# A change to a kernel

A Trainium2 kernel in raw Bass. Each change is traced through the code before it is run; then its result is given, and at the end why.

## The inputs

The reference program's inputs, by name, type and shape:

~~~text
L0_attn_x: float32 [16, 256, 128]
L0_attn_Wq: float32 [1024, 128]
L0_attn_Wk: float32 [256, 128]
L0_attn_Wv: float32 [256, 128]
L0_attn_Wo: float32 [128, 1024]
L0_attn_qA: float32 [8, 128]
L0_attn_qB: float32 [1024, 8]
L0_attn_kA: float32 [8, 128]
L0_attn_kB: float32 [256, 8]
L0_attn_vA: float32 [8, 128]
L0_attn_vB: float32 [256, 8]
L0_attn_oA: float32 [8, 1024]
L0_attn_oB: float32 [128, 8]
L0_ffn_router_w: float32 [8, 128]
L0_ffn_router_b: float32 [8]
L0_ffn_lang_w: float32 [4, 128]
L0_ffn_lang_b: float32 [4]
L0_ffn_w1: float32 [8, 128, 512]
L0_ffn_b1: float32 [8, 512]
L0_ffn_w2: float32 [8, 512, 128]
L0_ffn_b2: float32 [8, 128]
L1_attn_W_qkv: float32 [128, 384]
L1_attn_b_qkv: float32 [384]
L1_attn_W_out: float32 [128, 128]
L1_attn_b_out: float32 [128]
L1_ffn_gw: float32 [128, 32]
L1_ffn_gb: float32 [32]
L1_ffn_w1: float32 [32, 128, 64]
L1_ffn_b1: float32 [32, 64]
L1_ffn_w3: float32 [32, 128, 64]
L1_ffn_b3: float32 [32, 64]
L1_ffn_w2: float32 [32, 64, 128]
L1_ffn_b2: float32 [32, 128]
L1_ffn_sw1: float32 [128, 128]
L1_ffn_sb1: float32 [128]
L1_ffn_sw3: float32 [128, 128]
L1_ffn_sb3: float32 [128]
L1_ffn_sw2: float32 [128, 128]
L1_ffn_sb2: float32 [128]
~~~

## The kernel

This version passes the check below. Parts that the changes do not touch are left out, as marked.

~~~python
from contextlib import ExitStack
import numpy as np
import concourse.bass as bass
from concourse import mybir
F32 = mybir.dt.float32
F32R = mybir.dt.float32r
U32 = mybir.dt.uint32
I32 = mybir.dt.int32
ACT = mybir.ActivationFunctionType
ALU = mybir.AluOpType
AX_X = mybir.AxisListType.X
P = 128
NB, S, D = 16, 256, 128
T = S // P
NQ, NKV, HD = 16, 4, 64
# ... lines 16 to 20 left out
NH1, HD1, PAD1 = 16, 8, 32
G1 = NH1 * PAD1 // P
# ... lines 23 to 25 left out
NQKV0 = (NQ + 2 * NKV) * HD
# ... lines 27 to 44 left out
def transformer_layers(nc, a, out):
    with ExitStack() as ctx:
# ... lines 47 to 49 left out
        wo0 = sb("wo0", [P, NQ // 2, D])
# ... lines 51 to 63 left out
        ident = sb("ident", [P, P])
# ... lines 65 to 72 left out
        q_stk = sb("q_stk", [P, T, NQ, 2 * HD])
        k_stk = sb("k_stk", [P, T, NKV, 2, 2 * HD])
        v0 = sb("v0", [P, T, NKV, HD])
        qT = sb("qT", [P, NQ, S], F32R)
        kT = sb("kT", [P, NKV, 2, S], F32R)
# ... lines 78 to 91 left out
        gate_t = q_stk[:, :, :, :].rearrange("p t h d -> p (t h d)")[:, 0:12 * T * E1]            .rearrange("p (k t n) -> p k t n", k=12, t=T)
        cwT = sb("cwT", [P, S], F32R)
        ra, rb, ro = (prob[:, n, :, :].rearrange("p t s -> p (t s)") for n in range(3))
        spread = qT[:, :, :].rearrange("p h s -> p (h s)")[:, NQ * S - (C1 - 1) * P:]
        k_flat = k_stk[:, :, :, :, :].rearrange("p t h a c -> p (t h a c)")
        q_stk1 = k_flat[:, 0:T * NH1 * PAD1].rearrange("p (t h c) -> p t h c", t=T, h=NH1)
        k_stk1 = k_flat[:, T * NH1 * PAD1:].rearrange("p (t h c) -> p t h c", t=T, h=NH1)
# ... lines 99 to 101 left out
        lora_a = probT[0:RANK].rearrange("p c k s -> p (c k s)")[:, 0:3 * D + NQ * HD]
        lora_b = k_flat[0:RANK, 0:NQKV0 + D]
        stage = q_stk[:, :, :, :].rearrange("p t h d -> p (t h d)")
        stage3 = prob[:, :, :, :].rearrange("p c t s -> p (c t s)")
        bank = [ctx.enter_context(nc.psum_tensor(f"bank{i}", [P, 512], F32)) for i in range(8)]
# ... lines 107 to 130 left out
        xT_ready = [signal(f"xT_ready{s}") for s in range(4)]
# ... lines 132 to 137 left out
        stacked0 = signal("stacked0")
        qkv1_psum = signal("qkv1_psum")
        qkv1_ready = signal("qkv1_ready")
# ... lines 141 to 145 left out
        head_turned = signal("head_turned")
        head_turned_out = signal("head_turned_out")
# ... lines 148 to 162 left out
        route_in0 = signal("route_in0")
# ... lines 164 to 183 left out
        loads = [(lora_a, a["lora_a"]), (lora_b, a["lora_b"])] + [(dst[:], a[name]) for dst, name in (
            (wroute0, "wroute0"), (wgate1, "wgate1"), (b1_0, "b1_0"), (b13, "b13"), (w2_0, "w2_0"),
            (w2_1, "w2_1"), (wo1, "wo1"), (rope, "rope"), (ident, "ident"), (iota, "iota"))]
# ... lines 187 to 191 left out
        with nc.Block(no_gpsimd_drain=True) as block:
            @block.sync
            def _(sp):
                sp.dma_start(stage3[:, 0:NQKV0], a["wqkv0"]).then_inc(wqkv0_loaded, 16)
                for n, (_, _, src, st) in enumerate(splits):
# ... lines 197 to 200 left out
            def _(act):
                for dst, src in loads:
                    act.dma_start(dst, src).then_inc(w_loaded, 16)
# ... lines 204 to 218 left out
            def _(pe):
# ... lines 220 to 229 left out
                for j in range(NQ // 2):
# ... lines 231 to 235 left out
            def _(dve):
# ... lines 237 to 252 left out
                for n, (high, low, src, st) in enumerate(splits):
# ... lines 254 to 262 left out
        def one_turn(x_on, y_on, q_on, x_next=None, y_of=None):
            heads = [(0, h) for h in range(NQ) if x_on] + [(1, h) for h in range(NH1) if y_on]
            first1 = NQ if x_on else 0
            def s_bank(h):
                return bank[(0, 1, 7)[h % 3]]
            with nc.Block(no_gpsimd_drain=True) as block:
# ... lines 269 to 284 left out
                def _(pe):
                    def turn_xn(s, dst):
                        for t in range(T):
                            pe.wait_ge(normed[s], t + 1)
                            tr = pe.transpose(dst[:, t * P:(t + 1) * P], xn[:, t, :], ident[:, :])
                        tr.then_inc(xT_psum[s], 1)
                    def three(dst, lh, ll, rh, rl):
                        pe.matmul(dst, lh, rl, start=True, stop=False)
                        pe.matmul(dst, ll, rh, start=False, stop=False)
                        return pe.matmul(dst, lh, rh, start=False, stop=True)
                    def fill(blocks):
                        for j, block_in in enumerate(blocks):
                            tr = pe.transpose(bank[6][:, j * P:(j + 1) * P], block_in, ident[:, :])
                        return tr
                    def fill_q0(n):
                        if n >= 1:
                            pe.wait_ge(turned_out, n)
                        fill([q_stk[:, t, 2 * n + 2 + j, :] for j in range(2) for t in range(T)]).then_inc(turned, 1)
# ... lines 303 to 312 left out
                    def scores0(h, dst):
                        if h >= 2:
                            pe.wait_ge(turned_out, h // 2)
                        kv = h // (NQ // NKV)
                        for t in range(T):
                            q = qT[:, h, t * P:(t + 1) * P]
                            pe.matmul(dst[:, t * S:(t + 1) * S], q, kT[:, kv, 1, :], start=True, stop=False)
                            mm = pe.matmul(dst[:, t * S:(t + 1) * S], q, kT[:, kv, 0, :], start=False, stop=True)
                        return mm
                    def outputs0(h, slot):
                        dst = bank[4 + h // 2 % 2][HD * (h % 2):HD * (h % 2 + 1), 0:S]
                        if h % 2 == 0 and h >= 4:
                            pe.wait_ge(aT0_ready, h // 2 - 1)
                        for k in range(2):
                            mm = pe.matmul(dst, v0[:, k, h // (NQ // NKV), :], probT[:, slot, k, :],
                                           start=(k == 0), stop=(k == 1))
                        return mm
                    def project0(t, pairs):
# ... lines 331 to 335 left out
                        for j in pairs:
                            mm = pe.matmul(bank[6][:, t * D:(t + 1) * D], aT[:, j, t * P:(t + 1) * P],
                                           wo0[:, j, :], start=(j == 0 and t == 0), stop=(j == NQ // 2 - 1),
                                           skip_group_check=True)
                        if t == T - 1 and pairs[-1] == NQ // 2 - 1:
                            mm.then_inc(attn0_psum, 1)
                    def scores1(h, dst):
                        pe.wait_ge(turned1_out, 2 * (h // 8) + 2)
                        rows = slice(PAD1 * (h % 4), PAD1 * (h % 4 + 1))
                        for t in range(T):
                            mm = pe.matmul(dst[:, t * S:(t + 1) * S], qT[rows, h // 4, t * P:(t + 1) * P],
                                           kT[rows, h // 8, h // 4 % 2, :], start=True, stop=True)
                        return mm
                    def outputs1(h, slot):
                        g, j = h // 4, h % 4
                        dst = bank[4 + g % 2][PAD1 * j:PAD1 * (j + 1), 0:S]
                        if j == 0 and g < 2 and x_on:
                            pe.wait_ge(aT0_ready, NQ // 2 - 1 + g)
                        if j == 0 and g >= 2:
                            pe.wait_ge(aT1_ready, g - 1)
                        for k in range(2):
                            mm = pe.matmul(dst, qkv1[:, k, 2 * D + HD1 * h:2 * D + HD1 * h + PAD1], probT[:, slot, k, :],
                                           start=(k == 0), stop=(k == 1), tile_position=(0, PAD1 * j))
                        return mm
                    def router0(i):
                        if i in (3, 4):
                            project0(i - 3, range(0, 4))
                        if i in (5, 6):
                            for t in range(T):
                                project0(t, range(2 * i - 6, 2 * i - 4))
                        if i == 11:
                            turn_xn(1, bank[6])
                        if i == 13:
                            pe.wait_ge(xT_ready[1], 1)
                            for t in range(T):
# ... lines 371 to 380 stand in the diff
                        if n < 2 and y_on:
                            pe.wait_ge(exp_ready, 2 * (len(heads) - 1 + n))
                        if n >= 4:
                            pe.wait_ge(hid0_ready, 2 * (n - 3))
                        for c in range(2):
                            w = slice((2 * n + c) * P, (2 * n + c + 1) * P)
                            mm = three(bank[n % 4][:, c * S:(c + 1) * S], w1_0h[:, w], w1_0l[:, w],
                                       xT_h[:, 0, :], xT_l[:, 0, :])
                        mm.then_inc(hid0_psum, 1)
                    if y_on and not x_on:
                        for n in range(4):
                            fill_1(n)
                    for i in range(len(heads) + 5 if heads else 0):
                        if i < len(heads):
                            layer, h = heads[i]
                            if i >= 3:
                                pe.wait_ge(exp_ready, 2 * (i - 2))
                            (scores0, scores1)[layer](h, s_bank(i)).then_inc(scores_psum, 1)
                        if 3 <= i < len(heads) + 3:
                            n = i - 3
                            pe.wait_ge(prob_ready, 2 * (n + 1))
                            if n >= 2:
                                pe.wait_ge(probT_ready, n - 1)
                            for t in range(T):
                                for k in range(2):
                                    c = k * S + t * P
                                    tr = pe.transpose(bank[2 + n % 2][:, c:c + P],
                                                      prob[:, n % 4, t, k * P:(k + 1) * P], ident[:, :])
                            tr.then_inc(probT_psum, 1)
                        if i >= 5:
                            layer, h = heads[i - 5]
                            pe.wait_ge(probT_ready, i - 4)
                            (outputs0, outputs1)[layer](h, (i - 5) % 3).then_inc(heads_done, 1)
                        if x_on and i in FILLS0:
                            fill_q0(FILLS0.index(i))
                        if x_on and y_on and i in FILLS1:
# ... lines 417 to 435 stand in the diff
                                               wo1[:, g, :], start=(g == 0), stop=(g == G1 - 1))
                        mm.then_inc(attn1_psum, 1)
                    def router1(e):
                        if e == 2:
                            turn_xn(3, bank[6])
                        if e == 3:
                            pe.wait_ge(xT_ready[3], 1)
                            for t in range(T):
                                mm = pe.matmul(bank[7][:, E1 * t:E1 * (t + 1)], xT[:, t * P:(t + 1) * P],
                                               wgate1[:, :], start=True, stop=True)
                            mm.then_inc(logits1_psum, 1)
                    def down0(e):
                        pe.wait_ge(hid0_ready, 4 * (e + 1))
                        if e >= 2:
                            pe.wait_ge(exp_added, T * (e - 1))
                        for t in range(T):
                            for c in range(4):
                                mm = pe.matmul(bank[4 + e % 2][:, t * D:(t + 1) * D],
                                               hT[:, (e % 2) * 4 + c, t * P:(t + 1) * P], w2_0[:, 4 * e + c, :],
                                               start=(c == 0), stop=(c == 3))
                        mm.then_inc(exp_out, 1)
                    def turn_cw(cw, ready, psum):
                        pe.wait_ge(ready, 1)
                        for t in range(T):
                            tr = pe.transpose(bank[7][:, t * P:(t + 1) * P], cw[:, t, :], ident[:, :])
                        tr.then_inc(psum, 1)
                    if x_on:
                        for e in range(E0):
                            for f in range(2):
                                if 2 * e + f >= 2 or not y_on:
                                    up0(2 * e + f)
                            if e == 0 and y_on:
                                project1()
                            if e >= 1:
# ... lines 470 to 480 stand in the diff
                                                   cwT[:, t * P:(t + 1) * P].bitcast(F32), b2_0[:, :],
# ... lines 482 to 491 stand in the diff
                        if n >= 2:
                            pe.wait_ge(gated_ready, 2 * (n - 2) + 1)
                        for which in range(2):
                            for j, c in enumerate(chunks(n)):
                                w = slice(c * P, (c + 1) * P)
                                mm = three(bank[2 * which + n % 2][:, j * S:(j + 1) * S], w13_h[:, which, w],
                                           w13_l[:, which, w], xT_h[:, 1, :], xT_l[:, 1, :])
                        mm.then_inc(up1_psum, 1)
                    def spread1(n):
                        if n >= 2:
                            pe.wait_ge(hid1_ready, n)
                        for j, c in enumerate(chunks(n)):
                            mm = pe.matmul(bank[4][:, j * S:(j + 1) * S], spread[:, c * P:(c + 1) * P], cwT[:, :],
                                           start=True, stop=True)
                        mm.then_inc(spread_psum, 1)
                    def down1(n):
                        pe.wait_ge(hid1_ready, n + 1)
                        for j, c in enumerate(chunks(n)):
                            for t in range(T):
                                mm = pe.matmul(bank[6][:, t * D:(t + 1) * D],
                                               hT[:, 2 * (n % 4) + j, t * P:(t + 1) * P], w2_1[:, c, :],
                                               start=(n == 0 and t == 0), stop=False, skip_group_check=True)
                        mm.then_inc(down1_done, 1)
                    def beside1(n):
                        if q_on and n < 6:
                            if n == 0:
                                pe.wait_ge(xT_ready[0], 1)
                                if x_on:
                                    pe.wait_ge(exp_added, T * E0)
                            else:
                                pe.wait_ge(rotating, 2 * n)
                                pe.wait_ge(v0_ready, min(n, T))
                            t, j = QKV_ORDER[n]
                            tok, c = slice(t * P, (t + 1) * P), slice(512 * j, 512 * (j + 1))
                            three(bank[5][:, :], xT_h[:, 2, tok], xT_l[:, 2, tok], wqkv0_h[:, c], wqkv0_l[:, c])\
                                .then_inc(qkv0_psum, 1)
                        if x_on and n == 2:
                            turn_xn(2, bank[7])
                        if x_on and n in (3, 4):
                            t = n - 3
                            if t == 0:
                                pe.wait_ge(xT_ready[2], 1)
                            else:
                                pe.wait_ge(qkv1_ready, 1)
# ... lines 536 to 556 stand in the diff
                        beside1(0)
                        turn_cw(cw1, cw1_ready, cwT1_psum)
                        down1(0)
                        pe.wait_ge(cwT1_ready, 1)
                        pe.wait_ge(spread_loaded, y_of * 16 + 16)
                        spread1(1)
# ... lines 563 to 571 stand in the diff
                                           b2_1[:, :], start=False, stop=(t == T - 1), skip_group_check=True)
                        mm.then_inc(down1_done, 1)
# ... lines 574 to 579 stand in the diff
                        act.wait_ge(max_ready, h + 1)
                        if h >= 4:
                            act.wait_ge(probT_psum, h - 3)
                        if h >= 4:
                            act.wait_ge(rsum_ready, h - 3)
                        for t in range(T):
                            act.activation(prob[:, h % 4, t, :], s_bank(h)[:, t * S:(t + 1) * S], ACT.Exp,
                                           bias=nmax[:, h % 4, t:t + 1],
                                           accum_out=psums[:, h % 4, t:t + 1]).then_inc(exp_ready, 1)
                    def copy_probT(h):
                        act.wait_ge(probT_psum, h + 1)
                        if h >= 3:
                            act.wait_ge(heads_done, h - 2)
                        act.activation(probT[:, h % 3, :, :].rearrange("p k s -> p (k s)"), bank[2 + h % 2][:, :],
                                       ACT.Copy).then_inc(probT_ready, 1)
                    def copy_turned(n, dst):
                        act.wait_ge(turned, n + 1)
                        act.activation(dst.rearrange("p a s -> p (a s)"), bank[6][:, :], ACT.Copy)\
                            .then_inc(turned_out, 1)
                    def route_exp0(n):
                        act.wait_ge(route_in0, n + 1)
                        z = gate_z[:, :, 0:(NLANG, E0)[n]]
                        act.activation(z, z, ACT.Exp).then_inc(route_exp, 1)
                    for i in range(len(heads) + 6 if heads else 0):
                        if x_on and i - 1 in FILLS0:
                            n = FILLS0.index(i - 1)
                            copy_turned(n, qT[:, 2 * n + 2:2 * n + 4, :])
# ... lines 607 to 610 left out
                        if x_on and 6 <= i < NQ + 6 and i % 2 == 0:
# ... lines 612 to 639 left out
                    elif y_on:
                        act.wait_ge(route_in1, 1)
                        act.activation(gate_z[:, :, :], gate_z[:, :, :], ACT.Exp).then_inc(route_exp1, 1)
                    def silus(n):
                        for k in ([0] if n == 0 else [2 * n - 1, 2 * n]):
                            j = 0 if k == 0 else (k + 1) % 2
                            c = C1 - 1 if k == 0 else k - 1
                            act.wait_ge(up1_psum, n + 1)
                            if k >= 2:
                                act.wait_ge(gated_ready, k - 1)
                            act.activation(silu[:, k % 2, :], bank[n % 2][:, j * S:(j + 1) * S], ACT.Silu,
                                           bias=b13[:, 0, c:c + 1]).then_inc(silu_ready, 1)
                    def high_parts(m):
                        t, j = QKV_ORDER[m]
                        if j == 2:
                            act.wait_ge(rotating, 2 * (m + 1))
                            act.activation(v0[:, t, :, :].rearrange("p h d -> p (h d)"), bank[5][:, 256:512],
                                           ACT.Copy).then_inc(v0_ready, 1)
                        act.wait_ge(rotated, m + 1)
                        if j == 2:
                            for half in range(2):
                                hi = act.activation(k_stk[:, t, :, 0, half * HD:(half + 1) * HD].bitcast(F32R),
                                                    ro[:, 0:NKV * HD].rearrange("p (h d) -> p h d", d=HD), ACT.Copy)
                        else:
                            hi = act.activation(q_stk[:, t, 8 * j:8 * j + 8, 0:HD].bitcast(F32R),
                                                ro[:, :].rearrange("p (h d) -> p h d", d=HD), ACT.Copy)
# ... lines 666 to 684 stand in the diff
                    def refine(s):
                        pool.wait_ge(guessed[s], 1)
                        for n in range(3):
                            link(pool.tensor_tensor(newton[:, :], rstd[:, :], rstd[:, :], ALU.mult))
                            link(pool.tensor_tensor(newton[:, :], newton[:, :], var[:, :], ALU.mult))
                            link(pool.tensor_scalar(newton[:, :], newton[:, :], -0.5, 1.5, ALU.mult, ALU.add))
                            ins = pool.tensor_tensor(rstd[:, :], rstd[:, :], newton[:, :], ALU.mult)
                            if n < 2:
                                link(ins)
                        ins.then_inc(refined[s], 1)
                    if y_on:
                        pool.wait_ge(y_free, 1)
                        pool.tensor_tensor(xres_y[:, :, :], xres_x[:, :, :],
                                           bias[:, B_OUT1:B_OUT1 + D].unsqueeze(1).to_broadcast([P, T, D]),
                                           ALU.add).then_inc(handed, 1)
                    if x_on:
                        refine(1)
                    if q_on:
                        refine(0)
                    if y_on:
                        pool.wait_ge(attn1_psum, 1)
                        pool.dma_start(spread, a["spread"]).then_inc(spread_loaded, 16)
                        refine(3)
                    if x_on:
                        refine(2)
                    if q_on:
                        for m, (t, j) in enumerate(QKV_ORDER):
                            many = 8 if j < 2 else NKV
                            n = many * HD
                            xc = ra[:, 0:n].rearrange("p (h a d) -> p h a d", a=2, d=HALF)
                            xs = rb[:, 0:n].rearrange("p (h a d) -> p h a d", a=2, d=HALF)
                            o = ro[:, 0:n].rearrange("p (h a d) -> p h a d", a=2, d=HALF)
                            pool.wait_ge(rotating, 2 * (m + 1))
                            if m >= 1:
                                pool.wait_ge(stacked0, m)
                            pool.tensor_tensor(o[:, :, 0, :], xc[:, :, 0, :], xs[:, :, 1, :], ALU.subtract)\
                                .then_inc(rotated_half, 1)
                            pool.tensor_tensor(o[:, :, 1, :], xs[:, :, 0, :], xc[:, :, 1, :], ALU.add)\
                                .then_inc(rotated, 1)
                            pool.wait_ge(rotated_half, m + 1)
                            pool.wait_ge(rotated, m + 1)
                            pool.wait_ge(high_ready, m + 1)
                            o = ro[:, 0:n].rearrange("p (h d) -> p h d", d=HD)
                            if j < 2:
                                stk = q_stk[:, t, 8 * j:8 * j + 8, :]
                                lo = pool.tensor_tensor(stk[:, :, HD:2 * HD].bitcast(F32R), o, stk[:, :, 0:HD],
                                                        ALU.subtract)
                            else:
                                for half in range(2):
                                    lo = pool.tensor_tensor(k_stk[:, t, :, 1, half * HD:(half + 1) * HD].bitcast(F32R),
                                                            o, k_stk[:, t, :, 0, 0:HD], ALU.subtract)
                            lo.then_inc(stacked0, 1)
                @block.vector
                def _(dve):
# ... lines 739 to 742 left out
                    def finish(side):
                        for _ in side:
                            pass
# ... lines 746 to 767 left out
                    def split_xT(s, src, slot, whole):
# ... lines 769 to 777 left out
                        dve.tensor_tensor(xT_l[:, slot, :], src[:, 0:S], xT_h[:, slot, :].bitcast(F32), ALU.subtract)\
                            .then_inc(xT_ready[s], 1)
                    def softmax_steps(i, side):
# ... lines 781 to 799 left out
                        finish(side)
                    def stack1(i):
                        if i >= 8:
                            return
                        part = [slice(HD1 * n, HD1 * (n + 1)) for n in range(4)]
# ... lines 805 to 808 left out
                        if n == 0:
                            for p in (0, 2):
                                step(dve.tensor_copy(qs[:, :, part[p]].bitcast(F32R), q))
                            yield
                            own.settle()
                        if n == 1:
                            for p in (1, 3):
                                step(dve.tensor_tensor(qs[:, :, part[p]].bitcast(F32R), q, qs[:, :, part[0]],
# ... lines 817 to 819 left out
                        if n == 2:
                            for p in (0, 1):
                                step(dve.tensor_copy(ks[:, :, part[p]].bitcast(F32R), k))
                            yield
                            own.settle()
                        if n == 3:
                            for p in (2, 3):
                                step(dve.tensor_tensor(ks[:, :, part[p]].bitcast(F32R), k, ks[:, :, part[0]],
# ... lines 828 to 844 left out
                    def softmax_out(n, dst):
# ... lines 846 to 851 left out
                        step(dve.tensor_tensor(dst, gate_z[:, :, 0:n], wide(sc(2), n), ALU.mult))
# ... lines 853 to 866 left out
                    def hit(dst, slot, k, n):
                        return dve.tensor_tensor(dst, iota[:, 0:n].unsqueeze(1).to_broadcast([P, T, n]),
                                                 wide(topf[:, slot, :, k], n), ALU.is_equal)
                    def route0(i):
                        if i == 7:
# ... lines 872 to 879 left out
                            yield from norm_stats(1, xres_x)
                        if i == 10:
                            norm_apply(1, xres_x)
                        if i == 12:
                            yield from split_xT(1, bank[6], 0, True)
                        if i == 14:
# ... lines 886 to 892 left out
                            yield from softmax_in(g(0, NLANG), NLANG)
                            dve.sem_inc(route_in0, 1)
                        if i == 16:
                            dve.wait_ge(route_exp, 1)
                            yield from softmax_out(NLANG, g(1, NLANG))
# ... lines 898 to 910 left out
                            yield from softmax_in(g(3, E0), E0)
                            dve.sem_inc(route_in0, 1)
                        if i == 18:
                            dve.wait_ge(route_exp, 2)
                            yield from softmax_out(E0, g(4, E0))
                            yield from top(0, g(4, E0), E0)
                            step(dve.tensor_tensor(sc(3), top8[:, 0, :, 0], top8[:, 0, :, 1], ALU.add))
                            yield
                            own.settle()
                            step(dve.reciprocal(sc(4), sc(3)))
                            step(hit(g(5, E0), 0, 0, E0))
                            step(hit(g(6, E0), 0, 1, E0))
                            yield
                            own.settle()
                            step(dve.tensor_tensor(sc(5), top8[:, 0, :, 0], sc(4), ALU.mult))
                            step(dve.tensor_tensor(sc(6), top8[:, 0, :, 1], sc(4), ALU.mult))
                            yield
                            own.settle()
                            step(dve.tensor_tensor(g(7, E0), g(5, E0), wide(sc(5), E0), ALU.mult))
                            step(dve.tensor_tensor(g(8, E0), g(6, E0), wide(sc(6), E0), ALU.mult))
                            yield
                            own.settle()
                            step(dve.tensor_tensor(cw0[:, :, 0:E0], g(7, E0), g(8, E0), ALU.add))
# ... lines 934 to 947 stand in the diff
                        if x_on:
                            dve.wait_ge(scores_psum, NQ // 2)
                        dst = qT[:, n - 1:n + 1, :] if n % 2 else kT[:, n // 2, :, :]
                        dve.tensor_copy(dst.rearrange("p a s -> p (a s)"), bank[6][:, :]).then_inc(turned1_out, 1)
                    def beside_heads(i):
                        if x_on and y_on and i - 1 in FILLS1:
                            copy_turned1(FILLS1.index(i - 1))
# ... lines 955 to 962 stand in the diff
                        for n in range(4):
                            copy_turned1(n)
                    for i in range(len(heads) + 2 if heads else 0):
                        softmax_steps(i, beside_heads(i))
                    if x_on and y_on:
                        finish(beside_heads(NQ + NH1 + 2))
# ... lines 969 to 977 stand in the diff
                            dve.wait_ge(handed, 1)
                            step(dve.tensor_tensor(xres_y[:, :, :], bank[6][:, 0:S].rearrange("p (t d) -> p t d", t=T),
                                                   xres_y[:, :, :], ALU.add))
                            yield
                            own.settle()
                            yield from norm_stats(3, xres_y)
                        if e == 1:
                            norm_apply(3, xres_y)
                        if e == 2:
                            yield from split_xT(3, bank[6], 1, True)
                        if e == 3:
                            dve.wait_ge(logits1_psum, 1)
                            step(dve.tensor_tensor(g(0, E1), bank[7][:, 0:T * E1].rearrange("p (t n) -> p t n", t=T),
                                                   bias[:, B_GATE1:B_GATE1 + E1].unsqueeze(1).to_broadcast([P, T, E1]),
                                                   ALU.add))
                            yield
                            own.settle()
                            yield from softmax_in(g(0, E1), E1)
                            dve.sem_inc(route_in1, 1)
                        if e == 4:
                            dve.wait_ge(route_exp1, 1)
                            yield from softmax_out(E1, g(1, E1))
                            pairs = gate_t[:, 1, :, :].rearrange("p t (g b) -> p t g b", b=2)
# ... lines 1001 to 1017 left out
                        if e == 5:
                            yield from top(0, g(8, GROUPS), GROUPS)
# ... lines 1020 to 1035 left out
                        if e == 5:
# ... lines 1037 to 1046 left out
                            yield from top(1, g(11, E1), E1)
# ... lines 1048 to 1058 left out
                            step(dve.tensor_tensor(g(10, E1), g(6, E1), g(7, E1), ALU.add))
                            step(dve.tensor_tensor(g(11, E1), g(8, E1), g(9, E1), ALU.add))
                            yield
                            own.settle()
                            whole = g(2, E1)
                            step(dve.tensor_tensor(whole, g(10, E1), g(11, E1), ALU.add))
                            yield
                            own.settle()
                            step(dve.tensor_copy(cw1[:, :, 0:E1].bitcast(F32R), whole))
                            yield
                            own.settle()
                            step(dve.tensor_tensor(cw1[:, :, E1:2 * E1].bitcast(F32R), whole, cw1[:, :, 0:E1],
                                                   ALU.subtract))
                            yield
                            own.settle()
                            dve.sem_inc(cw1_ready, 1)
                    def add_expert(e):
                        dve.wait_ge(exp_out, e + 1)
                        for t in range(T):
                            dve.scalar_tensor_tensor(
                                out=xres_x[:, t, :], in0=bank[4 + e % 2][:, t * D:(t + 1) * D],
                                scalar=cw0[:, t, e:e + 1], in1=xres_x[:, t, :], op0=ALU.mult, op1=ALU.add)\
                                .then_inc(exp_added, 1)
                        dve.wait_ge(exp_added, T * (e + 1))
# ... lines 1083 to 1088 stand in the diff
                                dve.tensor_copy(cwT[:, :], bank[7][:, 0:S]).then_inc(cwT0_ready, 1)
                            if e == 7:
                                dve.wait_ge(biases0_psum, 1)
                                link(dve.tensor_tensor(xres_x[:, :, :],
                                                       bank[6][:, 0:S].rearrange("p (t d) -> p t d", t=T),
                                                       xres_x[:, :, :], ALU.add))
                            add_expert(e)
                    def gate_chunk(k):
                        n, j = (0, 0) if k == 0 else ((k + 1) // 2, (k + 1) % 2)
                        c = C1 - 1 if k == 0 else k - 1
                        dve.wait_ge(silu_ready, k + 1)
                        dst = hT[:, 0, :] if k == 0 else gated[:, n % 2, j, :]
                        dve.scalar_tensor_tensor(out=dst, in0=bank[2 + n % 2][:, j * S:(j + 1) * S],
                                                 scalar=b13[:, 1, c:c + 1], in1=silu[:, k % 2, :],
                                                 op0=ALU.add, op1=ALU.mult).then_inc(gated_ready, 1)
                        if k == 0:
                            dve.wait_ge(gated_ready, 1)
                            dve.sem_inc(hid1_ready, 1)
                    def weigh(n):
                        dve.wait_ge(spread_psum, n)
                        dve.wait_ge(gated_ready, 2 * n + 1)
                        if n >= 4:
                            dve.wait_ge(down1_done, n - 3)
# ... lines 1112 to 1114 left out
                    def beside1(n):
                        if x_on and n == 0:
                            yield from norm_stats(2, xres_x)
                        if q_on and n < 6:
                            m = n
                            t, j = QKV_ORDER[m]
                            many = 8 if j < 2 else NKV
# ... lines 1122 to 1126 left out
                            for k, dst in ((0, ra), (1, rb)):
                                table = rope[:, t, k + (0 if j < 2 else 2), :].unsqueeze(1)\
                                    .to_broadcast([P, 2 * many, HALF])
                                ins = dve.tensor_tensor(dst[:, 0:w].rearrange("p (h d) -> p h d", d=HALF),
# ... lines 1131 to 1135 left out
                        if x_on and n == 2:
                            yield from split_xT(2, bank[7], 0, False)
                        if x_on and n in (3, 4):
                            t = n - 3
                            dve.wait_ge(qkv1_psum, t + 1)
                            dve.tensor_tensor(qkv1[:, t, 0:3 * D], bank[7][:, 0:3 * D], bias[:, B_QKV1:B_QKV1 + 3 * D],
                                              ALU.add).then_inc(qkv1_ready, 1)
# ... lines 1143 to 1146 left out
                    finish(beside1(0))
                    for n in range(1, 9):
# ... lines 1149 to 1152 left out
                        finish(beside1(n))
# ... lines 1154 to 1158 left out
        one_turn(x_on=False, y_on=False, q_on=True)
        one_turn(x_on=True, y_on=False, q_on=True, x_next=1)
        with nc.Fori(1, NB) as b:
            one_turn(x_on=True, y_on=True, q_on=True, x_next=(b + 1) % NB, y_of=b - 1)
        one_turn(x_on=False, y_on=True, q_on=False, y_of=NB - 1)
        nc.sync.wait_ge(y_stored, 16 * (NB + 1))
def laid_out(i):
# ... lines 1166 to 1188 left out
    return {
# ... lines 1190 to 1194 left out
        "wo0": i["L0_attn_Wo"].T.reshape(NQ // 2, P, D).transpose(1, 0, 2),
# ... lines 1196 to 1211 left out
        "ident": np.eye(P, dtype=f),
# ... lines 1213 to 1215 left out
def kernel(**inputs):
    import concourse.bacc as bacc
    from concourse.bass_utils import run_bass_kernel_spmd
# ... lines 1219 to 1227 left out
~~~

## The check

Each version is built for the chip and then run in the instruction-level simulator with its race detector on. The run must end, and the outputs must be finite and agree with the reference within bounds. A version can fail by a data race, a semaphore race, a deadlock, NaN or inf, wrong values, a read of memory that it has not written, or a refusal by the build. The simulator fills memory that was never written with NaN and refuses most reads of bytes that still belong to an earlier tile. The race detector takes semaphore waits and drains, with what follows from them, as order. Queue order serves between TensorE's matmuls and transposes, except in the row-tile case below; on another engine it does not order a compute instruction's write after an earlier compute instruction's read, whatever the distance. It also counts as data races, when nothing orders them, two engines on one PSUM bank and 32-partition quadrant, reads included; two matmuls from different row tiles of one tiling mode into one bank and quadrant; and two Pool instructions in which different Q7 cores both read or both write the same 16 partitions, the cores being counted from each operand's start partition. A wait on an engine's compute instruction covers its earlier compute instructions. Most reads of SBUF or PSUM bytes last written under another tensor's name are refused, padding included.

## Change 1, to the kernel above

~~~diff
--- before.py
+++ after.py
@@ -371,10 +371,6 @@
                                 mm = pe.matmul(bank[6][:, 12 * t:12 * t + 12], xT[:, t * P:(t + 1) * P],
                                                wroute0[:, :], start=True, stop=True)
                             mm.then_inc(logits0_psum, 1)
-                    def next_xn():
-                        if x_on:
-                            pe.wait_ge(route_in0, 1)
-                        turn_xn(0, bank[6])
                     def up0(n):
                         if n == 0:
                             pe.wait_ge(xT_ready[1], 1)
@@ -417,19 +413,15 @@
                             fill_1(FILLS1.index(i))
                         if x_on and y_on and i >= NQ:
                             router0(i - NQ)
-                            if i == NQ + 15:
-                                next_xn()
                         if x_on and y_on and i in (len(heads) + 1, len(heads) + 2):
                             up0(i - len(heads) - 1)
                     if x_on and not y_on:
                         for i in range(NH1):
                             router0(i)
-                    if q_on and not y_on:
-                        next_xn()
                     def project1():
                         pe.wait_ge(aT1_ready, G1)
                         if x_on:
-                            pe.wait_ge(xT_ready[0], 1)
+                            pe.wait_ge(route_in0, 1)
                         for t in range(T):
                             for g in range(G1):
                                 mm = pe.matmul(bank[6][:, t * D:(t + 1) * D], aT[:, G1 + g, t * P:(t + 1) * P],
@@ -470,11 +462,15 @@
                                 down0(e - 1)
                             if y_on:
                                 router1(e)
+                            if e == 4 and q_on:
+                                turn_xn(0, bank[6])
                             if e == 5:
                                 if y_on:
                                     pe.wait_ge(route_in1, 1)
                                 turn_cw(cw0, cw0_ready, cwT0_psum)
                             if e == 7:
+                                if q_on:
+                                    pe.wait_ge(xT_ready[0], 1)
                                 pe.wait_ge(cwT0_ready, 1)
                                 for t in range(T):
                                     mm = pe.matmul(bank[6][:, t * D:(t + 1) * D],
@@ -482,10 +478,13 @@
                                                    start=True, stop=True)
                                 mm.then_inc(biases0_psum, 1)
                         down0(E0 - 1)
-                    elif y_on:
-                        project1()
-                        router1(2)
-                        router1(3)
+                    else:
+                        if y_on:
+                            project1()
+                            router1(2)
+                            router1(3)
+                        if q_on:
+                            turn_xn(0, bank[6])
                     def chunks(n):
                         return [C1 - 1] if n == 0 else [2 * n - 2, 2 * n - 1]
                     def up1(n):
@@ -536,21 +535,20 @@
                             tok = slice(t * P, (t + 1) * P)
                             three(bank[7][:, 0:3 * D], xT_h[:, 0, tok], xT_l[:, 0, tok], wqkv1_h[:, :],
                                   wqkv1_l[:, :]).then_inc(qkv1_psum, 1)
-                        if q_on and n >= 5:
-                            for m in ([n - 5] if n < 8 else [3, 4]):
-                                if m == 0:
-                                    pe.wait_ge(stacked0, 2)
-                                    if x_on:
-                                        pe.wait_ge(qkv1_ready, 2)
-                                else:
-                                    pe.wait_ge(head_turned_out, m)
-                                if m == 4:
-                                    pe.wait_ge(stacked0, 4)
-                                blocks = [k_stk[:, t, m, part, :] for part in range(2) for t in range(T)] if m < 4\
-                                    else [q_stk[:, t, j, :] for j in range(2) for t in range(T)]
-                                for j, block_in in enumerate(blocks):
-                                    tr = pe.transpose(bank[7][:, j * P:(j + 1) * P], block_in, ident[:, :])
-                                tr.then_inc(head_turned, 1)
+                    def fill_next(m):
+                        if m == 0:
+                            pe.wait_ge(stacked0, 2)
+                            if x_on:
+                                pe.wait_ge(qkv1_ready, 2)
+                        else:
+                            pe.wait_ge(head_turned_out, m)
+                        if m == NKV:
+                            pe.wait_ge(stacked0, 4)
+                        blocks = [k_stk[:, t, m, part, :] for part in range(2) for t in range(T)] if m < NKV\
+                            else [q_stk[:, t, j, :] for j in range(2) for t in range(T)]
+                        for j, block_in in enumerate(blocks):
+                            tr = pe.transpose(bank[7][:, j * P:(j + 1) * P], block_in, ident[:, :])
+                        tr.then_inc(head_turned, 1)
                     if y_on:
                         up1(0)
                         up1(1)
@@ -563,9 +561,13 @@
                         beside1(1)
                         for n in range(2, 9):
                             up1(n)
+                            if q_on and n in (6, 7):
+                                fill_next(2 * n - 11)
                             down1(n - 1)
                             spread1(n)
                             beside1(n)
+                            if q_on and n in (5, 6, 7):
+                                fill_next(2 * n - 10)
                         down1(8)
                         for t in range(T):
                             mm = pe.matmul(bank[6][:, t * D:(t + 1) * D], cwT[:, t * P:(t + 1) * P].bitcast(F32),
@@ -574,6 +576,9 @@
                     else:
                         for n in range(9):
                             beside1(n)
+                        if q_on:
+                            for m in range(NKV + 1):
+                                fill_next(m)
                 @block.scalar
                 def _(act):
                     def exps(h):
@@ -666,19 +671,18 @@
                         hi.then_inc(high_ready, 1)
                     def copy_first_turned(m):
                         act.wait_ge(head_turned, m + 1)
-                        dst = kT[:, m, :, :] if m < 4 else qT[:, 0:2, :]
+                        dst = kT[:, m, :, :] if m < NKV else qT[:, 0:2, :]
                         act.activation(dst.rearrange("p a s -> p (a s)"), bank[7][:, :], ACT.Copy)\
                             .then_inc(head_turned_out, 1)
                     for n in range(9):
+                        if q_on and n in (6, 7, 8):
+                            copy_first_turned(2 * n - 12)
                         if y_on:
                             silus(n)
+                        if q_on and n in (6, 7):
+                            copy_first_turned(2 * n - 11)
                         if q_on and 1 <= n < 7:
                             high_parts(n - 1)
-                        if q_on and n >= 6:
-                            copy_first_turned(n - 6)
-                    if q_on:
-                        copy_first_turned(3)
-                        copy_first_turned(4)
                 @block.gpsimd
                 def _(pool):
                     link = Chain(pool, pool_own).link
@@ -934,14 +938,14 @@
                             yield
                             own.settle()
                             dve.sem_inc(cw0_ready, 1)
-                    def norm_next(i):
-                        if i == 11:
+                    def norm_next(e):
+                        if e == 2:
                             if x_on:
                                 dve.wait_ge(x_loaded, 16)
                             yield from norm_stats(0, x_in)
-                        if i == 15:
+                        if e == 3:
                             norm_apply(0, x_in)
-                        if i == 16:
+                        if e == 6:
                             yield from split_xT(0, bank[6], 2, False)
                     def copy_turned1(n):
                         dve.wait_ge(turned1, n + 1)
@@ -955,8 +959,6 @@
                             yield
                         if x_on and y_on:
                             yield from stack1(i) if i < NQ else route0(i - NQ)
-                        if x_on and y_on and q_on:
-                            yield from norm_next(i - NQ)
                     if y_on and not x_on:
                         for i in range(8):
                             finish(stack1(i))
@@ -969,9 +971,6 @@
                     if x_on and not y_on:
                         for i in range(NH1 + 3):
                             finish(route0(i))
-                    if q_on and not y_on:
-                        for i in range(NH1 + 2):
-                            finish(norm_next(i))
                     def gate1(e):
                         if e == 0:
                             dve.wait_ge(attn1_psum, 1)
@@ -1083,6 +1082,8 @@
                     for e in range(E0):
                         if y_on:
                             finish(gate1(e))
+                        if q_on:
+                            finish(norm_next(e))
                         if x_on:
                             if e == 5:
                                 dve.wait_ge(cwT0_psum, 1)
~~~

### Trace

1. Hunks in order.
- `next_xn` is deleted, with its `pe.wait_ge(route_in0, 1)`; bank[6].
- Its two calls are deleted; `project1` waits on `route_in0` 1 instead of `xT_ready[0]` 1.
- PE expert loop: `turn_xn(0, bank[6])` at e == 4; `xT_ready[0]` wait at e == 7.
- Non-x branch: `project1`, `router1`, then `turn_xn(0, bank[6])` if q_on.
- The bank[7] transposes become `fill_next(m)`; `stacked0`, `qkv1_ready`, `head_turned`, `head_turned_out`.
- `fill_next` calls: y branch at n = 5, 6, 7; non-y branch after the loop.
- ACT `copy_first_turned` moves earlier; kT, qT[:, 0:2].
- DVE `norm_next` moves to expert indices 2, 3, 6; xn, bank[6], xT slot 2, `normed[0]`, `xT_ready[0]`.

2. Turns: A (q), B (x, q), C (x, y, q), D (y). NKV = 4, so `m == NKV` equals the old `m == 4`. The lines `e == 7` and `down0(E0 - 1)` are consistent with E0 = 8. The DVE `for e in range(E0)` loop runs in every turn, so `norm_next` still runs in A.

3. bank[6] in turn C, user by user.
- PE logits0 at i = 13, DVE read in `route0(14)`, then `dve.sem_inc(route_in0, 1)`. Is `project1` ordered after that read? It now waits `route_in0` 1, the wait `next_xn` used for the same overwrite. The DVE lines of i = 14 are left out.
- `project1` is read by `gate1(0)`. `turn_xn(2 → e == 2)` is `turn_xn(3, bank[6])`, unchanged, behind `normed[3]`.
- `gate1(2)` reads bank[6] in `split_xT(3, ...)`, whose last instruction increments `xT_ready[3]`. `router1(3)` waits `pe.wait_ge(xT_ready[3], 1)` at e = 3, ahead of the new transpose at e = 4. Closed.
- `split_xT(0, bank[6], 2, False)` at DVE e = 6 ends with `xT_ready[0]`; the bias matmul at PE e = 7 now waits on it.
- `down1(0)` follows `down1`'s `hid1_ready` 1, raised on DVE after the e == 7 read and `dve.wait_ge(exp_added, ...)`. Unchanged.

4. bank[6] in B and A. In B the old `route_in0` wait is gone. Is the transpose at e = 4 still behind the logits read? At e = 1 `down0(0)` increments `exp_out`; at e = 3 `down0(2)` waits `exp_added` ≥ T·1 = 2, produced by `add_expert(0)` on DVE after all of `route0`. A wait on an engine's compute instruction covers its earlier compute instructions, so the read is covered. In A bank[6] has no earlier user in the block.

5. xn is shared: could `norm_apply(0)` at DVE e = 3 overwrite it while `turn_xn(3)` reads? DVE e = 2 ran `split_xT(3)`; its wait line is left out, but it consumes the result signalled by `xT_psum[3]`. In B the earlier reader is `turn_xn(1)`, consumed by `split_xT(1)`. Later, `norm_apply(2)` follows `split_xT(0)` on DVE, which follows `turn_xn(0)`. xT slot 2 is written at e = 6 and read by PE `beside1(0)` after `xT_ready[0]`.

6. Norm scratch. The Pool `refine` lines use `rstd[:, :]`, `var[:, :]`, `newton[:, :]` with no index s, so all norms share them. New DVE order in C: stats(1), apply(1), stats(3) at e = 0, apply(3) at e = 1, stats(0) at e = 2, apply(0) at e = 3, stats(2) later. On DVE alone the pairs do not interleave.

7. Does the Pool order match? The Pool code is untouched:
`if x_on: refine(1)`, `if q_on: refine(0)`, `if y_on: ... refine(3)`, `if x_on: refine(2)`.
Each starts with `pool.wait_ge(guessed[s], 1)` and ends with `.then_inc(refined[s], 1)`. Before the change DVE ran 1, 0, 3, 2, matching. After it DVE runs 1, 3, 0, 2 in C.
- Pool finishes `refine(1)` and blocks on `guessed[0]`.
- `guessed[0]` belongs to norm 0, whose DVE code now starts at e = 2; all norm-0 DVE code is inside `norm_next`.
- DVE at e = 1 runs `norm_apply(3, xres_y)`, which needs the refined rstd. No printed line waits on `refined[3]`; the bodies of `norm_stats` and `norm_apply` are left out (746 to 767).
- The constraint can still be formed from printed lines: Pool's `refine(3)` writes `rstd`, and the passing version has no race, so a DVE wait on `refined[3]` lies in `norm_stats(3)` or `norm_apply(3)`, both at e ≤ 1.
- Cycle: DVE at e ≤ 1 waits `refined[3]`; Pool reaches `refine(3)` only after `refine(0)`; `refine(0)` waits `guessed[0]`; DVE raises that at e = 2. Neither moves.
- A stale count could only help if `guessed[0]` or `refined[3]` kept a value between turns. The waits are constants (1) in a `Fori` body, and `refined[3]` has never been raised before the first C trip, while `guessed[0]` at 1 from B would have broken the passing loop's ordering. The reset lines are left out.

8. Turns A and B for the same order. A: Pool `refine(0)` only; DVE stats e = 2, apply e = 3, PE `turn_xn(0)` waits `normed[0]`, split at e = 6. B: Pool 1, 0, 2 and DVE 1, 0, 2 agree; PE e = 4 needs DVE e = 3's apply, which precedes `add_expert(3)` and follows `add_expert(2)` needing `down0(2)` at PE e = 3. No cycle, so both turns finish.

9. `fill_next` order in C: n = 5 → m 0; n = 6 → 1, 2; n = 7 → 3, 4. ACT: n = 6 → copy 0, silus, copy 1, `high_parts(5)`; n = 7 → 2, 3; n = 8 → 4. PE `fill_next(1)` after `up1(6)` waits copy 0, which precedes `silus(6)`; copy 1 follows `silus(6)`, needing `up1(6)`, already issued. `fill_next(4)` needs `stacked0` 4, from `high_parts(3)` at ACT n = 4. These close, but the run does not get that far in C.

10. Same in A and B: all fills come after PE `beside1(5)`. ACT at n = 6 waits `head_turned` 1 before `high_parts(5)`. `fill_next(0)` needs `stacked0` 2 (`high_parts(1)`, ACT n = 2) and PE `beside1(5)` needs `rotating` 10 and `v0_ready` 2, all from earlier ACT steps. `fill_next(4)` needs `stacked0` 4. Bank[7] reuse is chained by `head_turned_out` m, and by `qkv1_ready` 2 for m = 0. No operand changes shape or engine, and no buffer grows.

11. Weighing. The bank[6] and bank[7] accesses in A and B are likely each closed by a wait, so no race is expected before the loop. In the first trip of C the Pool order 1, 0, 3 meets the DVE order 1, 3, 0 and forms a cycle on every schedule. The forecast is a deadlock in the first loop trip.

Verdict before the run: it deadlocks (chance of passing: 3 in 100).

### Result

The version deadlocked.

~~~text
DeadlockException: Deadlock detected!
simulate(): machine quiescent with 49 timeline(s) still parked — deadlock:
  core 0 I-2388: parked on SemWait { wait: SyncWait { sync_type: semaphore, id: 119, ant_name: Some("normed3"), wait_mode: sem_ge_imm, wait_value: Some(1), wait_reg: None }, receive_overhead_ns: 29 }
  core 0 I-3113: parked on SemWait { wait: SyncWait { sync_type: semaphore, id: 177, ant_name: Some("hid0_psum"), wait_mode: sem_ge_imm, wait_value: Some(7), wait_reg: None }, receive_overhead_ns: 4 }
  core 0 I-3280: parked on SemWait { wait: SyncWait { sync_type: semaphore, id: 120, ant_name: Some("guessed0"), wait_mode: sem_ge_imm, wait_value
~~~

## Trying a fix

Step 7 found it. The printed part of the message, cut after the third entry, shows Pool's wait on `guessed0`, PE's `router1(2)` wait for `normed3` ≥ 1 and a wait for `hid0_psum` ≥ 7 after six `up0` calls. Pool must serve norms 1, 3, 0, 2, so `refine(3)` moves first.

~~~diff
--- before.py
+++ after.py
@@ -704,10 +704,10 @@
                     if x_on:
                         refine(1)
-                    if q_on:
-                        refine(0)
                     if y_on:
                         pool.wait_ge(attn1_psum, 1)
                         pool.dma_start(spread, a["spread"]).then_inc(spread_loaded, 16)
                         refine(3)
+                    if q_on:
+                        refine(0)
                     if x_on:
                         refine(2)
~~~

Pool now follows DVE in all four turns: 0; 1, 0, 2; 1, 3, 0, 2; 3. `project1` raises `attn1_psum` without needing norm 0, and the spread load keeps that wait, so the cycle opens. Counts and space stay the same. The remaining risk is a race hidden in the loop, in the shared norm scratch or around the moved fills, where some lines are left out; the printed waits seem to cover both, so a pass is likely. Chance of passing: 85 in 100.

The patched version passed the check.

The pass confirms that the reordered Pool lines end the deadlock and that no further fault shows in the simulator; the patched version was not run on a chip. The patch cures the fault and keeps the whole change. The `attn1_psum` wait that now stands ahead of `refine(0)` adds no new condition in turn C: DVE itself waits for `attn1_psum` at e = 0, before norm 0 at e = 2. The moved fills passed with the rest, but no run tested them alone.

## Why change 1 failed

The rule comes from the code: an engine blocked at a wait runs nothing behind it. DVE needs norm 3 refined at e = 1, by a wait that is inferred because its line is left out, and raises `guessed[0]` only at e = 2 or later. Pool must therefore reach `refine(3)` without first waiting for `guessed[0]`. In the original kernel the same Pool lines were safe in turn C because `norm_next` ran beside the heads, giving DVE the order 1, 0, 3, 2. A chip would hang too (not run): the Trainium skill's "Debugging Trainium Hangs" names semaphore waits that cannot be satisfied as a cause of hangs.

The trace in hindsight. Step 7 decided it. It rested on the left-out bodies of `norm_stats` and `norm_apply` and on unprinted semaphore resets; the deadlock bears out the cycle and shows that no stale count releases it. Step 4 stands: `T * (e - 1)` in `down0(2)` is 2. Step 10 is false in "all from earlier ACT steps": ACT raises `v0_ready`, but in the printed code it only waits on `rotating`, and Pool raises `stacked0` after ACT's `high_ready`. This did not bear on the verdict. Steps 3 and 5 also rested on left-out DVE waits; the patched version keeps those bank[6] and xn accesses and passed the race detector.

To carry over. When a step that hands work to another engine through a semaphore pair (`guessed`, `refined`) is moved on one engine, list the waits and increments of those handshakes on both engines for every combination of turn flags. Check that no wait stands ahead of an increment on which, through the other engine, it depends. Where each handshake must finish before the next one starts, as here, the two orders must agree.
